# A change to a kernel

A Trainium2 kernel in raw Bass. Each change is traced through the code before it is run; then its result is given, and at the end why.

## The inputs

From the reference program:

~~~python
kernel_name = 'mk_seq_postln_d1_jaxref_r8_8279a6'
~~~

The reference program's inputs, by name, type and shape:

~~~text
L0_attn_hidden_states: float32 [8, 512, 256]
L0_attn_Wq: float32 [256, 256]
L0_attn_Wk: float32 [256, 256]
L0_attn_Wv: float32 [256, 256]
L0_attn_Wo: float32 [256, 256]
L0_attn_Wg1: float32 [8, 256]
L0_attn_Wg2: float32 [256, 8]
L0_attn_o_norm_weight: float32 [8]
L0_ffn_shared_w1: float32 [2, 256, 176]
L0_ffn_shared_b1: float32 [2, 176]
L0_ffn_shared_w2: float32 [2, 176, 256]
L0_ffn_shared_b2: float32 [2, 256]
L0_ffn_routed_w1: float32 [16, 256, 176]
L0_ffn_routed_b1: float32 [16, 176]
L0_ffn_routed_w2: float32 [16, 176, 256]
L0_ffn_routed_b2: float32 [16, 256]
L0_ffn_centroids: float32 [16, 256]
L0_ffn_bias: float32 [16]
~~~

## The kernel

This version passes the check below. Parts that the changes do not touch are left out, as marked.

~~~python
import struct
from contextlib import ExitStack
import concourse.bass as bass
from concourse import mybir
from concourse.alu_op_type import AluOpType as ALU
ACT = mybir.ActivationFunctionType
AX = mybir.AxisListType
F32 = mybir.dt.float32
F16 = mybir.dt.float16
BF16 = mybir.dt.bfloat16
I32 = mybir.dt.int32
P = 128
B, S, D = 8, 512, 256
H, HD = 32, 8
CHUNK, TOPK = 32, 4
NCH = S // CHUNK
NT = S // P
KT = D // P
CPT = P // CHUNK
KORDER = (0, 1, 3, 2)
HG = 4
NG = H // HG
SLOTS = 4
HW = 64
CR = SLOTS * HD
QW = D + D + D + HD
NE, NS, DF, KR = 16, 2, 176, 4
FS, FR = NS * DF, NE * DF
NSH = 3
CHUNKS = [(0, P), (P, P), (2 * P, FS - 2 * P)] + [(FS + P * i, P) for i in range(FR // P)]
NC = len(CHUNKS)
# ... lines 32 to 36 left out
UNIT = 2.0 ** 15
# ... lines 38 to 44 left out
SW = 1280
NU = 5
TU = NG * NU
RING = 2
PAIRS = ((0, 1, 0, 1, 0), (2, 1, 0, 2, 1), (0, 1, 2, 0, 1), (2, 0, 1, 2, 1))
BACK = ((2, 2, 2, 2, 2), (3, 3, 3, 3, 3), (3, 2, 4, 3, 3), (3, 3, 3, 3, 2))
C_FIRST, C_TOPK, C_MAX, C_BIAS = (0, 3), (3, 11), (11, 22), (22, 25)
# ... lines 52 to 59 left out
H_ID, H_IND, H_RST = 0, 128, 192
H_W = H_RST + H * CPT * (2 + 3 + 4)
G_ID, G_CQ, G_W = 0, 128, 384
ROW_G1 = 64
GRING = 4
R_SEL, R_MAX = CR, CR + NCH
UNITS2 = struct.unpack("f", struct.pack("ee", UNIT, UNIT))[0]
# ... lines 67 to 74 left out
def build(nc, xT_d, x_d, wa_d, wg2_d, wo_d, w1_d, w2_d, cent_d, b2_d, cf_d, ch_d, cg_d, out_d, gates_d, rows_d):
    with ExitStack() as ctx:
        def sb(name, shape, dt=F32):
            return ctx.enter_context(nc.sbuf_tensor(name, shape, dt))
        def sem(name):
            return ctx.enter_context(nc.semaphore(name))
        W1 = sb("W1", [P, 2, KT, FS + FR], F16)
        W2 = sb("W2", [P, 2, NC, D], F16)
        WA = sb("WA", [P, KT, QW])
# ... lines 84 to 87 left out
        CH = sb("CH", [P, H_W], F16)
        CG = sb("CG", [P, G_W], BF16)
        xT = sb("xT", [P, KT, S])
        UK = sb("UK", [P, 6144])
        UQ = sb("UQ", [P, HG * SW])
        EK = UK[:, 0:4096].bitcast(F16).rearrange("p (t h w) -> p t h w", t=NT, h=H)
        rot = UK[:, 4096:6144].rearrange("p (t c) -> p t c", t=NT)
        EQ = UQ[:, 0:4096].bitcast(F16).rearrange("p (t h w) -> p t h w", t=NT, h=H)
        PT = (UK[:, 0:HG * SW].rearrange("p (h w) -> p h w", h=HG),
              UQ[:, :].rearrange("p (h w) -> p h w", h=HG))
        ropeb = sb("ropeb", [P, 2 * D])
        KB = ropeb[:, :].rearrange("p (k d) -> p k d", k=KT)
# ... lines 100 to 102 left out
        qT = sb("qT", [P, KT, S])
# ... lines 104 to 118 left out
        CM = sb("CM", [P, H, SW // CHUNK])
# ... lines 120 to 128 left out
        x1n = sb("x1n", [P, NT, D])
# ... lines 130 to 139 left out
        g1T = sb("g1T", [P, D])[0:ROW_G1 + HD, :]
        gTp = GR[0:GP, 0:S // 2].bitcast(F16)
        B2 = GR[0:GP, S // 2:S].bitcast(F16).rearrange("p (e d) -> p e d", e=2)
        gF = sb("gF", [NE, S])
        gB = sb("gB", [P, GRING, S])
        hr = sb("hr", [P, 2, S])
        B2F = hr[0:GP, 0, 0:D]
# ... lines 147 to 153 stand in the diff
        sin = CF[:, C_SIN:C_SIN + 16].rearrange("p (t f) -> p t f", t=NT)
        avg = CF[:, C_AVG:C_AVG + CPT]
        bmask = CF[:, C_BM:C_BM + 16]
        gm_c = CF[:, C_GM:C_GM + 64].rearrange("p (t n) -> p t n", t=NT)
# ... lines 158 to 161 left out
        ind = CH[:, H_IND:H_IND + 64].rearrange("p (t n) -> p t n", t=NT)
        inner = (None,) + tuple(CH[:, H_RST + o:H_RST + o + H * CPT * n] for o, n in ((0, 2), (H * CPT * 2, 3), (H * CPT * 5, 4)))
        identb = CG[:, G_ID:G_ID + P]
        causal_q = CG[:, G_CQ:G_CQ + 2 * P]
# ... lines 166 to 169 left out
        s_one = sem("s_one")
        act_w = sem("act_w")
        dve_w = sem("dve_w")
        s_xT = sem("s_xT")
# ... lines 174 to 179 stand in the diff
        act_e = sem("act_e")
        pool_e = sem("pool_e")
        pe_qT = sem("pe_qT")
        act_qT = sem("act_qT")
        pe_km = sem("pe_km")
        dve_kb = sem("dve_kb")
# ... lines 186 to 201 left out
        pe_g1 = sem("pe_g1")
        act_g1 = sem("act_g1")
# ... lines 204 to 206 left out
        act_p = sem("act_p")
        pool_v = sem("pool_v")
        pool_p = sem("pool_p")
        pe_pv = sem("pe_pv")
# ... lines 211 to 217 left out
        dve_x1 = sem("dve_x1")
# ... lines 219 to 222 left out
        pe_rt = sem("pe_rt")
        act_rt = sem("act_rt")
        dve_g = sem("dve_g")
# ... lines 226 to 230 left out
        s_gB = [sem(f"s_gB{n}") for n in range(GRING)]
# ... lines 232 to 238 left out
        dve_out = sem("dve_out")
        def settled_wait(eng, which, count):
            if not isinstance(count, int):
                count = eng.to_reg(count)
                eng.wait_ge(s_one, 1)
            eng.wait_ge(which, count)
# ... lines 245 to 247 left out
        def _(sp):
            sp.sem_inc(s_out, 16)
            sp.dma_start(xT[:, :, :], xT_d[0:1].rearrange("o (k p) s -> p (o k) s", p=P)).then_inc(s_xT, 16)
            for dst, src in ((WA[:, :, :], wa_d.rearrange("(k p) n -> p k n", p=P)),
                             (CF[:, :], cf_d), (CH[:, :], ch_d), (CG[:, :], cg_d)):
                sp.dma_start(dst, src).then_inc(s_const, 16)
# ... lines 254 to 256 left out
            sp.dma_start(UK[:, 0:FS + FR], w1_v[0]).then_inc(s_w[0], 16)
            sp.dma_start(UQ[:, 0:FS + FR], w1_v[1]).then_inc(s_w[1], 16)
            for dst, src in ((WG2[0:HD, :], wg2_d), (WG2[ROW_G1:ROW_G1 + HD, :], wg2_d), (B2F, b2_d),
                             (WO[:, :, :], wo_d.rearrange("(k p) n -> p k n", p=P)),
                             (CENTF[:, :, :], cent_d.rearrange("(k p) n -> p k n", p=P))):
                sp.dma_start(dst, src).then_inc(s_small, 16)
            sp.dma_start(qf[:, 0:13 * D].rearrange("p (c n) -> p c n", n=D), w2_v[:, 0:13]).then_inc(s_w[2], 16)
            sp.dma_start(k0f[:, 0:12 * D].rearrange("p (c n) -> p c n", n=D), w2_v[:, 13:NC]).then_inc(s_w[3], 16)
            def load_xT(b):
                sp.dma_start(xT[:, :, :], xT_d[bass.ds(b, 1)].rearrange("o (k p) s -> p (o k) s", p=P)).then_inc(s_xT, 16)
            def load_x(b):
                settled_wait(sp, pool_v, (b + 1) * NG + 1)
                sp.dma_start(x[:, :, :], x_d[bass.ds(b, 1)].rearrange("o (t p) d -> p (o t) d", p=P)).then_inc(s_x, 16)
            def store(b):
                settled_wait(sp, dve_out, (b + 1) * NT)
                sp.dma_start(out_d[bass.ds(b, 1)].rearrange("o (t p) d -> p (o t) d", p=P), x1n[:, :, :]).then_inc(s_out, 16)
            def selection_out(b):
                for n in range(2):
                    sp.wait_ge(act_sel, 2 * b + n + 1)
                    sp.dma_start(rows_d[16 * n:16 * n + 16].rearrange("(q h) n s -> (h n) q s", q=2), stage_sel[n]).then_inc(s_sel, 16)
            def bias_rows(b):
                sp.wait_ge(s_sel, 32 * (b + 1))
                sp.wait_ge(pe_mx, (b + 1) * TU + 1)
                for e in range(2):
                    r = 64 * e + R_SEL
                    sp.dma_start(qET[r:r + NCH, :, :], rows_d.rearrange("(a e) n s -> e n a s", e=2)[e]).then_inc(s_rows, 16)
                sp.wait_ge(act_neg, 2 * (b + 1))
                for e in range(2):
                    r = 64 * e + R_MAX
                    sp.dma_start(qET[r:r + 1, :, :], negT[e::2, :]).then_inc(s_rows, 16)
            def spread_gates(m):
                sp.wait_ge(act_gF, m + 1)
# ... lines 289 to 294 stand in the diff
                    if g >= GRING:
                        sp.wait_ge(dve_h, g - GRING + 2)
                    for p0, p1, e in gate_pieces(c):
                        sp.dma_start(gB[p0:p1, g % GRING, :], gates_d[m % 2, e:e + 1, :].to_broadcast([p1 - p0, S])
                                     ).then_inc(s_gB[g % GRING], 16)
            sp.wait_ge(pe_g1, 1)
            load_xT(1)
            selection_out(0)
# ... lines 303 to 311 stand in the diff
                load_x(b)
            spread_gates(B - 1)
            store(B - 1)
            sp.wait_ge(s_out, 16 * B + 16)
        @block.tensor
        def _(pe):
            for credit in (pe_km, pe_gate, pe_mx, pe_oT):
                pe.sem_inc(credit, 1)
            pe.sem_inc(pe_y, 2)
            pe.sem_inc(pe_pv, 2)
            pe.wait_ge(s_const, 16 * N_CONST)
            def project_v(b, j):
# ... lines 324 to 331 stand in the diff
                                   start=(k == 0), stop=(k == KT - 1))
                mm.then_inc(pe_proj, 1)
            def project(b, first, last):
# ... lines 335 to 348 stand in the diff
                for m in range(KT):
                    for j in range(first, last):
                        mm = pe.transpose(PS[:, m, j * P:(j + 1) * P], rot[:, j, m * P:(m + 1) * P], ident)
                    if last == NT:
                        mm.then_inc(pe_qT, 1)
# ... lines 354 to 360 stand in the diff
            def chunk_gates(b):
# ... lines 362 to 369 stand in the diff
                for j in range(NT):
                    for pr in range(2):
                        mm = pe.transpose(PSH[:, bank, pr * S + j * P:pr * S + (j + 1) * P],
                                          E[:, j, bass.ds(g * HG + 2 * pr, 2), :].rearrange("p h w -> p (h w)"), identh)
                mm.then_inc(done, 1)
# ... lines 375 to 415 left out
            def x1_transpose(m):
                pe.wait_ge(dve_ln, (m + 1) * NT)
                for k in range(KT):
                    for j in range(NT):
                        mm = pe.transpose(PS[:, 4 + k, j * P:(j + 1) * P], x1n[:, j, k * P:(k + 1) * P], ident)
                    mm.then_inc(pe_x1T, 1)
            def router(m):
# ... lines 423 to 429 stand in the diff
                                       start=(n == 0), stop=(n == 3 * KT - 1))
                mm.then_inc(pe_rt, 1)
            def gate_rows(m):
                settled_wait(pe, dve_g, m + 1)
# ... lines 434 to 458 left out
            def down(m, c, slot, j):
# ... lines 460 to 462 left out
                for a, e in ((0, 0), (0, 1), (1, 0)):
                    last = isinstance(c, int) and c == NC - 1 and (a, e) == (1, 0)
                    mm = pe.matmul(PS[:, BK_Y + j // 2, (j % 2) * D:(j % 2 + 1) * D], hp[0:w, slot, a, j * P:(j + 1) * P],
                                   W2[0:w, e, bass.ds(c, 1), :].rearrange("p o n -> p (o n)"), start=False, stop=last,
                                   skip_group_check=True)
# ... lines 468 to 480 stand in the diff
                if m is not None:
                    router(m)
                    for part in range(3):
                        up(m, 0, part)
                chunk_gates(b)
# ... lines 486 to 493 stand in the diff
                    for j in range(NT):
                        down(m, 0, 0, j)
                    for j in range(NT):
                        down(m, 1, 1, j)
                if m is None:
                    pe.wait_ge(act_w, 6)
                    pe.wait_ge(dve_w, 7)
                pe.wait_ge(act_g1, b + 1)
                settled_wait(pe, dve_gm, b * 3 + 1)
                for i in range(NG // 2):
                    for u in range(2):
# ... lines 505 to 509 left out
                        if u == 0:
                            pe.wait_ge(pool_e, (b + 1) * NT + 1)
# ... lines 512 to 530 left out
                settled_wait(pe, dve_gm, (b + 1) * 3)
                for i in range(MAX_STEPS):
                    for u in range(MU):
                        if u == 1 and i == 0:
                            pe.wait_ge(act_kz, (b + 1) * NG + 1)
                            pe.wait_ge(act_eq, (b + 1) * NG + 1)
                        pe.wait_ge(dve_cm, b * TU + i * MU + u + 1)
# ... lines 538 to 577 left out
                def unit(g, gs, d):
                    pe.wait_ge(act_p, b * TU + g * NU + d + 1 + RING - BACK[gs][d])
# ... lines 580 to 582 left out
                def outputs(g, gs, n):
                    t = KORDER[n]
                    pe.wait_ge(pool_p, (b * NG + g) * NT + n + 1)
                    if n == 0:
                        pe.wait_ge(pool_v, b * NG + g + 1 + 1)
                        pe.wait_ge(dve_o, b * NG + g + 1)
# ... lines 589 to 592 left out
                    if n == NT - 1:
                        mm.then_inc(pe_pv, 1)
                def to_tokens(g):
                    n = b * NG + g
                    pe.wait_ge(dve_o, n + 1 + 1)
                    pe.wait_ge(dve_otok, n + 1)
                    for j in range(NT):
                        mm = pe.transpose(PS[:, BK_OT, j * P:(j + 1) * P], osb[:, j * P:(j + 1) * P], ident)
                    mm.then_inc(pe_oT, 1)
# ... lines 602 to 618 left out
                    for u in range(2):
                        group(i * 2 + 2 + u, 2 + u)
                if more:
                    pe.wait_ge(act_p, (b + 1) * TU + RING - 1)
                    project_v(b + 1, 0)
# ... lines 624 to 635 stand in the diff
                    if k:
                        pe.wait_ge(act_aT, b * KT + k)
                    for j in range(NT):
                        mm = pe.transpose(PS[:, BK_AT, j * P:(j + 1) * P], eg[:, j, k * P:(k + 1) * P], ident)
                    mm.then_inc(pe_aT, 1)
                def project_out(k):
                    pe.wait_ge(act_aT, b * KT + k + 1)
                    pe.wait_ge(dve_otok, (b + 1) * NG + 1)
                    for j in range(NT):
                        mm = pe.matmul(PS[:, 4 + j // 2, (j % 2) * D:(j % 2 + 1) * D], aT[:, k, j * P:(j + 1) * P],
                                       WO[:, k, :], start=(k == 0 and j % 2 == 0), stop=(k == KT - 1), skip_group_check=True)
# ... lines 647 to 663 stand in the diff
                turn(b, b - 1, True)
            turn(B - 1, B - 2, False)
            m = B - 1
            x1_transpose(m)
# ... lines 668 to 680 left out
        def _(act):
# ... lines 682 to 685 left out
            nc.scalar.activation(hr[:, 1, 0:1], CF[:, 0:1], ACT.Exp).then_inc(act_p, RING)
            for n in range(2):
                act.wait_ge(s_w[n], 16)
                nc.scalar.activation(W1[:, 0, n, :], (UK, UQ)[n][:, 0:FS + FR], ACT.Copy).then_inc(act_w, 1)
            def high_w2(n):
                c0, c1 = ((0, 13), (13, NC))[n]
                act.wait_ge(s_w[n + 2], 16)
                src = qf if n == 0 else kz[:, :, :].rearrange("p a s -> p (a s)").bitcast(F32)
                nc.scalar.activation(W2[:, 0, c0:c1, :].rearrange("p c n -> p (c n)"), src[:, 0:(c1 - c0) * D],
                                     ACT.Copy).then_inc(act_w, 1)
            def relu(m, c, slot):
# ... lines 697 to 700 left out
                nc.scalar.activation(hr[0:w, slot, :], PS[0:w, BK_H[c % 2], :], ACT.Relu, bias=bias).then_inc(act_h, 1)
            def high(m, c, slot):
# ... lines 703 to 705 left out
                else:
                    act.wait_ge(dve_h, m * (NC - NSH) + c - NSH + 2)
                act.wait_ge(pe_y, m * NC + c + 1)
                nc.scalar.activation(hp[0:w, slot, 0, :], hr[0:w, slot, :], ACT.Copy).then_inc(s_high, 1)
# ... lines 710 to 713 left out
            def x1T_parts(m):
                for k in range(KT):
                    act.wait_ge(pe_x1T, m * KT + k + 1)
                    if k == 0:
                        act.wait_ge(pe_y, m * NC + 2)
                    nc.scalar.activation(x1T[:, 0, k, :], PS[:, 4 + k, :], ACT.Copy).then_inc(act_x1T, 1)
# ... lines 720 to 723 left out
            def gate_rows(m):
# ... lines 725 to 727 left out
                nc.scalar.activation(gF[:, :], PS[0:NE, BK_Y, :], ACT.Copy).then_inc(act_gF, 1)
                act.wait_ge(pe_gT, m + 1)
                nc.scalar.activation(gTp, PSH[0:GP, BK_Y + 1, 0:S], ACT.Copy).then_inc(act_gT, 1)
            def stack_high(b, first, last):
                for j in range(first, last):
                    act.wait_ge(dve_rope, b * NT + j + 1)
                    if j == 0:
                        act.wait_ge(pe_pv, b * NG + 2)
                    for E, c0, s0, step in ((EQ, 0, 0, 1), (EK, D, 0, 2)):
                        src = rot[:, j, c0:c0 + D].rearrange("p (h d) -> p h d", h=H).unsqueeze(2).to_broadcast([P, H, 2, HD])
                        dst = E[:, j, :, 0:CR].rearrange("p h (s d) -> p h s d", s=SLOTS)[:, :, s0:s0 + step + 1:step, :]
                        nc.scalar.activation(dst, src, ACT.Copy).then_inc(act_e, 1)
            def turned(b, j):
                act.wait_ge(pe_proj, b * NT + j + 1)
                if j < 2:
                    act.wait_ge(pe_pv, b * NG + 1)
                t = PS[:, j, :].rearrange("p (h u f) -> p (h u) f", h=2 * H, u=2)
                o = rot[:, j, :].rearrange("p (h u f) -> p (h u) f", h=2 * H, u=2)
                w = ropew[:, j, :].rearrange("p (h u f) -> p (h u) f", h=2 * H, u=2)
                for f in range(HD // 2):
# ... lines 748 to 775 stand in the diff
                        n = b * NG + i * 2 + u
                        if m is not None:
                            c = i * 2 + C_TOPK[0] + u
                            relu(m, c, (C_TOPK[0] + u) % 2)
                        act.wait_ge(pe_ek, n + 1)
                        nc.scalar.activation(kz[:, bass.ds(i * 4 + u * 2, 2), :],
                                             PSH[:, 2, :].rearrange("p (a s) -> p a s", a=2), ACT.Copy).then_inc(act_kz, 1)
                        act.wait_ge(pe_eq, n + 1)
                        nc.scalar.activation(qET[:, bass.ds(i * 4 + u * 2, 2), :],
                                             PSH[:, 3, :].rearrange("p (a s) -> p a s", a=2), ACT.Copy).then_inc(act_eq, 1)
                        if m is not None:
                            high(m, c, (C_TOPK[0] + u) % 2)
                for i in range(0, MAX_STEPS):
                    for u in range(MC):
# ... lines 790 to 792 left out
                        if i == 0 and u in (1, 2):
                            act.wait_ge(pe_sel, 2 * b + u)
                            nc.scalar.activation(stage_sel[u - 1], PSH[:, BK_H[(c + 1) % 2], :].rearrange("p (q s) -> p q s", q=2),
                                                 ACT.Copy, scale=-OFF).then_inc(act_sel, 1)
# ... lines 797 to 802 left out
                def maxima(n):
                    act.wait_ge(pe_neg, 2 * b + n + 1)
                    s0, s1 = ((0, 3 * P), (3 * P, S))[n]
                    nc.scalar.activation(negT[:, s0:s1], PS[0:H, 2 + n, s0:s1], ACT.Copy, scale=1.0 / UNIT).then_inc(act_neg, 1)
# ... lines 807 to 818 left out
                def probabilities(g, gs):
                    for d in range(NU):
                        act.wait_ge(pe_sc, b * TU + g * NU + d + 1)
                        if d == 0:
                            act.wait_ge(pe_pv, b * NG + g + 1)
                        bank = (0, 2, BK_Y)[PAIRS[gs][d]]
                        src = PS[:, bank:bank + 2, :]
                        if d < HG:
                            o = 512 * (d // 2)
                            dst = PT[gs % 2][:, 2 * (d % 2):2 * (d % 2) + 2, o:o + 512]
                        else:
                            dst = PT[gs % 2].rearrange("p (a e) w -> p e a w", e=2)[:, :, :, 1024:SW]
                            src = src.rearrange("p e (a w) -> p e a w", a=2)
                        nc.scalar.activation(dst, src, ACT.Exp, scale=SCALE).then_inc(act_p, 1)
                probabilities(0, 0)
                probabilities(1, 1)
# ... lines 835 to 853 stand in the diff
            high_w2(1)
            act.wait_ge(s_small, 16 * N_SMALL)
            nc.scalar.activation(CENT[:, 0], CENTF[:, :, :], ACT.Copy).then_inc(act_w, 1)
            nc.scalar.activation(B2[:, 0, :], B2F, ACT.Copy).then_inc(act_w, 1)
# ... lines 858 to 870 left out
        def _(pool):
# ... lines 872 to 876 left out
            nc.gpsimd.memset(vst[:, :, :, :, HD:HD + 1], DENOM).then_inc(s_init, 1)
            pool.drain()
            pool.wait_ge(dve_w, 2)
            def low(m, c, slot):
                w = CHUNKS[c][1] if isinstance(c, int) else P
                pool.wait_ge(s_high, m * NC + c + 1)
# ... lines 883 to 903 stand in the diff
                        pool.drain()
                        for i in range(0, steps):
                            for u in range(n):
                                low(m, i * n + first + u, (first + u) % 2)
                    for c in range(*C_BIAS):
                        low(m, c, c % 2)
                def stage(g, gs):
                    settled_wait(pool, pe_pv, b * NG + g + 1)
                    vg = v[:, :, bass.ds(g * HG * HD, HG * HD)].rearrange("p t (h d) -> p t h d", h=HG)
                    nc.gpsimd.tensor_scalar(vst[:, gs % 2, :, :, 0:HD], vg, 1.0, 0.0, ALU.mult, ALU.add).then_inc(pool_v, 1)
                def causal(g, gs):
                    for n, t in enumerate(KORDER):
                        if n != 2:
                            settled_wait(pool, act_p, b * TU + g * NU + (2, HG, HG, NU)[n] + RING)
# ... lines 918 to 920 left out
                settled_wait(pool, act_v, (b + 1) * 2)
# ... lines 922 to 936 left out
        def _(dve):
            for credit in (dve_x1, dve_z, dve_o, dve_otok, dve_h):
                dve.sem_inc(credit, 1)
            dve.sem_inc(dve_cm, RING)
# ... lines 941 to 947 left out
            def low_w2(n):
                c0, c1 = ((0, 13), (13, NC))[n]
                dve.wait_ge(act_w, n + 3)
                src = qf if n == 0 else kz[:, :, :].rearrange("p a s -> p (a s)").bitcast(F32)
                nc.vector.tensor_tensor(W2[:, 1, c0:c1, :].rearrange("p c n -> p (c n)"), src[:, 0:(c1 - c0) * D],
                                        W2[:, 0, c0:c1, :].rearrange("p c n -> p (c n)"), ALU.subtract).then_inc(dve_w, 1)
# ... lines 954 to 956 left out
            def gated(m, c, slot, split=False):
# ... lines 958 to 960 left out
                nc.vector.tensor_tensor(hr[:, slot, :], hr[:, slot, :], gB[:, r, :], ALU.mult).then_inc(dve_h, 1)
# ... lines 962 to 965 left out
            def inverse_root(n, between=None):
                a, y, t, w, z = (buf[:, 0:n] for buf in (ms, ry, rt, rw, rz))
                link(nc.vector.tensor_scalar(y.bitcast(I32), a.bitcast(I32), -0.5, float(ROOT), ALU.mult, ALU.add))
                link(nc.vector.tensor_tensor(t, y, y, ALU.mult))
                link(nc.vector.tensor_tensor(t, t, a, ALU.mult))
                nc.vector.scalar_tensor_tensor(out=w, in0=t, scalar=QUAD[0][0], in1=t, op0=ALU.add, op1=ALU.mult)
                link(nc.vector.scalar_tensor_tensor(out=z, in0=t, scalar=QUAD[1][0], in1=t, op0=ALU.add, op1=ALU.mult))
                if between is not None:
# ... lines 974 to 980 stand in the diff
                for j in range(NT):
                    nc.vector.bn_aggr(mv[:, j, :], st6[:, j, :])
# ... lines 983 to 988 stand in the diff
            def x1T_parts(m):
                for k in range(KT):
                    dve.wait_ge(act_x1T, m * KT + k + 1)
                    nc.vector.tensor_tensor(x1T[:, 1, k, :], PS[:, 4 + k, :], x1T[:, 0, k, :], ALU.subtract).then_inc(dve_x1T, 1)
            def route(m):
# ... lines 994 to 1004 left out
                link(nc.vector.scalar_tensor_tensor(out=gat[:, :, :], in0=rrep[:, :, 0:NE], scalar=BIG, in1=sc[:, :, 0:NE],
                                                    op0=ALU.is_gt, op1=ALU.mult))
                link(nc.vector.tensor_reduce(gsum[:, :], gat[:, :, :], AX.X, ALU.add))
                link(nc.vector.tensor_scalar(gsum[:, :], gsum[:, :], 1e-8, None, ALU.max))
                link(nc.vector.reciprocal(gsum[:, :], gsum[:, :]))
# ... lines 1010 to 1023 stand in the diff
                    o = rot[:, j, :].rearrange("p (h u f) -> p h u f", h=2 * H, u=2)
                    w = (ropew[:, j, :] if b else ropeb[:, :]).rearrange("p (h u f) -> p h u f", h=2 * H, u=2)
                    if b:
                        dve.wait_ge(act_rope, (b - 1) * NT + j + 1)
                    else:
                        dve.wait_ge(pe_proj, b * NT + j + 1)
# ... lines 1030 to 1034 left out
                    nc.vector.tensor_tensor(o[:, :, 0, :], o[:, :, 0, :], w[:, :, 1, :], ALU.subtract)
                    nc.vector.tensor_tensor(o[:, :, 1, :], o[:, :, 1, :], w[:, :, 0, :], ALU.add).then_inc(dve_rope, 1)
                    dve.drain()
            def block_diagonal(b):
                dve.wait_ge(pe_km, b + 1 + 1)
# ... lines 1040 to 1046 stand in the diff
                if part == 0:
                    dve.wait_ge(pe_gate, b * 3 + j + 1)
                    nc.vector.tensor_tensor(gmask[:, :, 0:w], PS[:, bank, :].rearrange("p (h n) -> p h n", n=NCH)[:, :, 0:w],
                                            gm_c[:, j:j + 1, 0:w].to_broadcast([P, H, w]), ALU.add).then_inc(dve_gm, 1)
                    dve.drain()
                for h in range(part * H // 2, (part + 1) * H // 2):
                    nc.vector.max(top8[:, h, :], gmask[:, h, 0:w])
            def select(j, part):
                w = CPT * (j + 1)
                heads = lambda t: t.rearrange("p (h n) -> p h n", n=w)
                eq, under, count = (flag[:, n, 0:H * w] for n in range(3))
# ... lines 1058 to 1071 left out
                ins = link(nc.vector.tensor_tensor(cbias[:, j, :, 0:w], heads(under), heads(eq), ALU.add))
                if j == NT - 1:
                    ins.then_inc(dve_sel, 1)
            def turn(b, m, more):
# ... lines 1076 to 1083 left out
                else:
                    low_w2(1)
                    dve.wait_ge(act_w, 6)
                    nc.vector.tensor_tensor(CENT[:, 1], CENTF[:, :, :], CENT[:, 0], ALU.subtract).then_inc(dve_w, 1)
                    nc.vector.tensor_tensor(B2[:, 1, :], B2F, B2[:, 0, :], ALU.subtract).then_inc(dve_w, 1)
                    nc.vector.tensor_scalar(WO[:, :, :], WO[:, :, :], onw, None, ALU.mult).then_inc(dve_w, 1)
                waiting = iter(range(*C_TOPK) if m is not None else ())
                def gate_next():
                    for c in waiting:
                        gated(m, c, c % 2)
                        break
                best(b, 1, 3, 0)
# ... lines 1096 to 1101 stand in the diff
                    best(b, j, bank, 1)
                    gate_next()
                    select(j, 0)
                    gate_next()
                    select(j, 1)
                    gate_next()
                settled_wait(dve, pe_gate, (b + 1) * 3 + 1)
                for i in range(0, MAX_STEPS):
                    for u in range(MU):
                        dve.wait_ge(pe_mx, b * TU + i * MU + u + 1 + 1)
                        h0, d = (i * (NG // MAX_STEPS) + u // NU) * HG, u % NU
                        src = PS[:, 2 * (u % RING):2 * (u % RING) + 2, :].rearrange("p e (c k) -> p e c k", k=CHUNK)
                        if d < HG:
                            dst = CM[:, bass.ds(h0 + 2 * (d % 2), 2), 16 * (d // 2):16 * (d // 2) + 16]
                        else:
                            dst = CM[:, bass.ds(h0, HG), 32:40].rearrange("p (a e) c -> p e a c", e=2)
                            src = src.rearrange("p e (a c) k -> p e a c k", a=2)
                        nc.vector.tensor_reduce(dst, src, AX.X, ALU.max).then_inc(dve_cm, 1)
# ... lines 1120 to 1123 left out
                for j in range(NT):
                    w = CPT * (j + 1)
                    link(nc.vector.scalar_tensor_tensor(out=rep[:, :, 0:w], in0=cbias[:, j, :, 0:w], scalar=-OFF * UNIT,
                                                        in1=CM[:, :, MOFF[j] // CHUNK:MOFF[j] // CHUNK + w],
                                                        op0=ALU.mult, op1=ALU.add))
# ... lines 1129 to 1136 stand in the diff
                def keep(g, u):
                    dve.wait_ge(pe_oT, b * NG + g + 1 + 1)
                    nc.vector.tensor_copy(otok[:, :, u * HG:(u + 1) * HG, :],
                                          PS[:, BK_OT, :].rearrange("p (t h d) -> p t h d", t=NT, h=HG)[:, :, :, 0:HD + 1]
                                          ).then_inc(dve_otok, 1)
                def two_groups(i, last):
# ... lines 1143 to 1151 left out
                    inverse_root(NT * 2 * HG, None if last else lambda: copy_outputs(i * 2 + 2))
                    link(nc.vector.scalar_tensor_tensor(out=sq[:, :, :, 0:HD], in0=otok[:, :, :, 0:HD],
                                                        scalar=0.5 * HD ** 0.5 * LEAD,
                                                        in1=tok(ry).unsqueeze(3).to_broadcast([P, NT, 2 * HG, HD]),
                                                        op0=ALU.mult, op1=ALU.mult))
# ... lines 1157 to 1163 stand in the diff
                two_groups(NG // 2 - 1, True)
                if more:
                    rope(b + 1, 0, 2)
                if m is not None:
                    settled_wait(dve, s_out, 16 * m + 32)
                dve.wait_ge(s_x, 16 * b + 16)
                for i in range(2):
                    dve.wait_ge(pe_att, 2 * b + i + 1)
                    nc.vector.tensor_tensor(x1n[:, 2 * i:2 * i + 2, :].rearrange("p t d -> p (t d)"), PS[:, 4 + i, :],
                                            x[:, 2 * i:2 * i + 2, :].rearrange("p t d -> p (t d)"), ALU.add).then_inc(dve_x1, 1)
# ... lines 1174 to 1176 left out
            for n in range(2):
                dve.wait_ge(act_w, n + 1)
                nc.vector.tensor_tensor(W1[:, 1, n, :], (UK, UQ)[n][:, 0:FS + FR], W1[:, 0, n, :], ALU.subtract).then_inc(dve_w, 1)
# ... lines 1180 to 1249 left out
~~~

## The check

Each version is built for the chip and then run in the instruction-level simulator with its race detector on. The run must end, and the outputs must be finite and agree with the reference within bounds. A version can fail by a data race, a semaphore race, a deadlock, NaN or inf, wrong values, a read of memory that it has not written, or a refusal by the build. The simulator fills memory that was never written with NaN and refuses most reads of bytes that still belong to an earlier tile.

## Change 1, to the kernel above

~~~diff
--- before.py
+++ after.py
@@ -147,7 +147,8 @@
         hp = sb("hp", [P, 2, 2, S], F16)
         PS = ctx.enter_context(nc.psum_tensor("PS", [P, 8, 512], F32))
         PSH = PS[:, :, :].bitcast(F16)
-        BK_H, BK_Y = (4, 5), 6
+        BK_H, BK_Y, BK_G = (4, 5), 6, 2
+        KM = D
         BK_PV, BK_OT, BK_AT = 4, 5, 3
         ident = CF[:, C_ID:C_ID + P]
         cos = CF[:, C_COS:C_COS + 16].rearrange("p (t f) -> p t f", t=NT)
@@ -174,6 +175,7 @@
         s_x = sem("s_x")
         s_out = sem("s_out")
         pe_proj = sem("pe_proj")
+        pe_v = sem("pe_v")
         dve_rope = sem("dve_rope")
         act_rope = sem("act_rope")
         act_v = sem("act_v")
@@ -289,6 +291,9 @@
                 sp.dma_start(gates_d[m % 2], gF[:, :]).then_inc(s_gd, 16)
                 sp.wait_ge(s_gd, 16 * m + 16)
                 for c in range(NSH, NC):
+                    if m < B - 2 and c == NSH + GRING:
+                        sp.wait_ge(pe_g1, m + 2)
+                        load_xT(m + 2)
                     if m < B - 1 and c == C_MAX[0] + 7:
                         selection_out(m + 1)
                     g = m * (NC - NSH) + c - NSH
@@ -303,9 +308,6 @@
             bias_rows(0)
             load_x(0)
             for b in range(1, B):
-                if b < B - 1:
-                    sp.wait_ge(pe_g1, b + 1)
-                    load_xT(b + 1)
                 spread_gates(b - 1)
                 bias_rows(b)
                 store(b - 1)
@@ -324,8 +326,10 @@
                 if j == 0:
                     pe.wait_ge(s_xT, 16 * b + 16)
                 for k in range(KT):
-                    pe.matmul(PS[:, BK_Y + j // 2, (j % 2) * D:(j % 2 + 1) * D], xT[:, k, j * P:(j + 1) * P],
-                              WA[:, k, 2 * D:3 * D], start=(k == 0), stop=(k == KT - 1))
+                    mm = pe.matmul(PS[:, BK_Y + j // 2, (j % 2) * D:(j % 2 + 1) * D], xT[:, k, j * P:(j + 1) * P],
+                                   WA[:, k, 2 * D:3 * D], start=(k == 0), stop=(k == KT - 1))
+                if j % 2:
+                    mm.then_inc(pe_v, 1)
             def project_qk(b, j):
                 for k in range(KT):
                     mm = pe.matmul(PS[:, j, :], xT[:, k, j * P:(j + 1) * P], WA[:, k, 0:2 * D],
@@ -335,14 +339,10 @@
                 for j in range(first, last):
                     project_v(b, j)
                     project_qk(b, j)
-            def spare(bank, count):
-                for _ in range(count):
-                    pe.matmul(PS[:, bank, D:2 * D], identb, causal_q, start=True, stop=True)
             def rank_rows(b):
-                pe.wait_ge(act_v, 2 * b + 2)
                 for k in range(KT):
                     for r, t in ((0, 0), (ROW_G1, D)):
-                        mm = pe.matmul(PS[r:r + HD, BK_Y, 0:D], WA[:, k, 3 * D:QW], xT[:, k, t:t + D], start=(k == 0),
+                        mm = pe.matmul(PS[r:r + HD, BK_G, 0:D], WA[:, k, 3 * D:QW], xT[:, k, t:t + D], start=(k == 0),
                                        stop=(k == KT - 1), tile_position=(0, r))
                 mm.then_inc(pe_g1, 1)
             def transpose_q(b, first, last):
@@ -354,7 +354,7 @@
             def chunk_means(b, first, last):
                 for j in range(first, last):
                     for m in range(KT):
-                        mm = pe.matmul(PS[:, BK_Y + 1, D + m * NCH + j * CPT:D + m * NCH + (j + 1) * CPT],
+                        mm = pe.matmul(PS[:, BK_Y, KM + m * NCH + j * CPT:KM + m * NCH + (j + 1) * CPT],
                                        rot[:, j, D + m * P:D + (m + 1) * P], avg, start=True, stop=True)
                 if last == NT:
                     mm.then_inc(pe_km, 1)
@@ -362,8 +362,9 @@
                 pe.wait_ge(act_qT, (b + 1) * KT)
                 pe.wait_ge(dve_kb, (b + 1) * KT)
                 for j, bank in ((1, 3), (2, 0), (3, 1)):
+                    heads = lambda t: t.rearrange("p (h n) -> p h n", n=NCH)[:, :, 0:CPT * (j + 1)]
                     for m in range(KT):
-                        mm = pe.matmul(PS[:, bank, m * D:(m + 1) * D], qT[:, m, j * P:(j + 1) * P], KB[:, m, :],
+                        mm = pe.matmul(heads(PS[:, bank, m * D:(m + 1) * D]), qT[:, m, j * P:(j + 1) * P], heads(KB[:, m, :]),
                                        start=True, stop=True)
                     mm.then_inc(pe_gate, 1)
             def stack(E, bank, g, done):
@@ -423,7 +424,6 @@
                 pe.wait_ge(dve_z, 2 * m + 1)
                 pe.wait_ge(act_x1T, (m + 1) * KT)
                 pe.wait_ge(dve_x1T, (m + 1) * KT)
-                pe.wait_ge(act_g1, min(m + 2, B) if isinstance(m, int) else m + 2)
                 for j in range(NT):
                     for n, (k, a, c) in enumerate((k, a, c) for k in range(KT) for a, c in ((0, 0), (0, 1), (1, 0))):
                         mm = pe.matmul(PS[:, BK_Y, j * NE:(j + 1) * NE], x1T[:, a, k, j * P:(j + 1) * P], CENT[:, c, k, :],
@@ -468,13 +468,12 @@
                 if j == NT - 1:
                     mm.then_inc(pe_y, 1)
             def turn(b, m, more):
-                rank_rows(b)
+                if m is not None:
+                    x1_transpose(m)
                 pe.wait_ge(dve_rope, b * NT + 2)
                 transpose_q(b, 0, 2)
+                pe.wait_ge(act_v, 2 * b + 1)
                 chunk_means(b, 0, 2)
-                if m is not None:
-                    spare(0, 16)
-                    x1_transpose(m)
                 pe.wait_ge(dve_rope, (b + 1) * NT)
                 transpose_q(b, 2, NT)
                 chunk_means(b, 2, NT)
@@ -486,8 +485,10 @@
                 if m is not None:
                     for part in range(3):
                         up(m, 1, part)
-                    spare(2, 12)
+                    pe.wait_ge(act_v, 2 * b + 2)
                     gate_rows(m)
+                rank_rows(b)
+                if m is not None:
                     for part in range(3):
                         up(m, 2, part)
                     open_outputs(m)
@@ -624,12 +625,6 @@
                 to_tokens(NG - 2)
                 for t in range(NT):
                     outputs(NG - 1, NG - 1, t)
-                if more:
-                    pe.wait_ge(act_p, (b + 1) * TU + RING)
-                    project_v(b + 1, 1)
-                to_tokens(NG - 1)
-                if more:
-                    project_qk(b + 1, 0)
                 def heads_out(k):
                     pe.wait_ge(act_p, (b + 1) * TU + RING)
                     pe.wait_ge(dve_on, b * (NG // 2) + (k + 1) * NG // 4)
@@ -647,17 +642,19 @@
                         if j % 2 and k == KT - 1:
                             mm.then_inc(pe_att, 1)
                 heads_out(0)
+                to_tokens(NG - 1)
                 if more:
+                    project_qk(b + 1, 0)
                     project_qk(b + 1, 1)
-                    project_v(b + 1, 2)
+                    project_v(b + 1, 1)
+                heads_out(1)
                 project_out(0)
-                heads_out(1)
-                if more:
-                    project_v(b + 1, 3)
                 project_out(1)
                 if more:
                     project_qk(b + 1, 2)
                     project_qk(b + 1, 3)
+                    project_v(b + 1, 2)
+                    project_v(b + 1, 3)
             project(0, 0, NT)
             turn(0, None, True)
             for b in range(1, B - 1):
@@ -748,28 +745,30 @@
                     nc.scalar.activation(o[:, :, f], t[:, :, f], ACT.Copy, scale=cos[:, j, f:f + 1])
                     ins = nc.scalar.activation(w[:, :, f], t[:, :, f], ACT.Copy, scale=sin[:, j, f:f + 1])
                 ins.then_inc(act_rope, 1)
-            def copy_v(b):
-                for i in range(2):
-                    act.wait_ge(pe_proj, b * NT + (2, 3 if b else 4)[i])
-                    if i == 0:
-                        act.wait_ge(dve_x1, 2 * b + 1)
-                    nc.scalar.activation(v[:, 2 * i:2 * i + 2, :].rearrange("p t d -> p (t d)"), PS[:, BK_Y + i, :],
-                                         ACT.Copy).then_inc(act_v, 1)
+            def copy_v(b, i):
+                act.wait_ge(pe_v, 2 * b + i + 1)
+                act.wait_ge(dve_x1, 2 * b + 1)
+                nc.scalar.activation(v[:, 2 * i:2 * i + 2, :].rearrange("p t d -> p (t d)"), PS[:, BK_Y + i, :],
+                                     ACT.Copy).then_inc(act_v, 1)
+            def rank_copy(b):
+                act.wait_ge(pe_g1, b + 1)
+                nc.scalar.activation(g1T, PS[0:ROW_G1 + HD, BK_G, 0:D], ACT.Copy).then_inc(act_g1, 1)
             def turn(b, m, more):
-                act.wait_ge(pe_g1, b + 1)
-                nc.scalar.activation(g1T, PS[0:ROW_G1 + HD, BK_Y, 0:D], ACT.Copy).then_inc(act_g1, 1)
                 if m is not None:
                     x1T_parts(m)
+                    copy_v(b, 1)
+                stack_high(b, 2, 3)
                 for k in range(KT):
                     act.wait_ge(pe_qT, b * KT + k + 1)
                     nc.scalar.activation(qT[:, k, :], PS[:, k, :], ACT.Copy).then_inc(act_qT, 1)
                 if m is not None:
                     route(m)
-                stack_high(b, 2, NT)
-                if m is not None:
                     chunks(m, 0, 1)
+                stack_high(b, 3, NT)
                 if m is not None:
                     gate_rows(m)
+                rank_copy(b)
+                if m is not None:
                     chunks(m, 1, C_FIRST[1])
                 for i in range(0, NG // 2):
                     for u in range(2):
@@ -835,19 +834,21 @@
                 for i in range(0, NG // 2 - 1):
                     for u in range(2):
                         probabilities(i * 2 + 2 + u, 2 + u)
-                for k in range(KT):
-                    if more and k == 0:
-                        turned(b + 1, 0)
+                def heads_copy(k):
                     act.wait_ge(pe_aT, b * KT + k + 1)
                     nc.scalar.activation(aT[:, k, :], PS[:, BK_AT, :], ACT.Copy).then_inc(act_aT, 1)
-                    if more and k == 0:
-                        turned(b + 1, 1)
+                heads_copy(0)
+                if more:
+                    turned(b + 1, 0)
+                    turned(b + 1, 1)
+                heads_copy(1)
                 if more:
                     stack_high(b + 1, 0, 2)
-                    copy_v(b + 1)
+                    copy_v(b + 1, 0)
                     turned(b + 1, 2)
                     turned(b + 1, 3)
-            copy_v(0)
+            copy_v(0, 0)
+            copy_v(0, 1)
             high_w2(0)
             act.wait_ge(dve_w, 2)
             stack_high(0, 0, 2)
@@ -883,21 +884,37 @@
                 nc.gpsimd.tensor_tensor(hp[0:w, slot, 1, :], hr[0:w, slot, :], hp[0:w, slot, 0, :],
                                         ALU.subtract).then_inc(pool_hp, 1)
             def turn(b, m):
+                def stack_low(j, n):
+                    E, c0, hi, lo, step = ((EQ, 0, 0, 2, 1), (EK, D, 0, 1, 2))[n]
+                    pool.wait_ge(act_e, (b * NT + j) * 2 + n + 1)
+                    src = rot[:, j, c0:c0 + D].rearrange("p (h d) -> p h d", h=H).unsqueeze(2).to_broadcast([P, H, 2, HD])
+                    e4 = E[:, j, :, 0:CR].rearrange("p h (s d) -> p h s d", s=SLOTS)
+                    ins = nc.gpsimd.tensor_tensor(e4[:, :, lo:lo + step + 1:step, :], src,
+                                                  e4[:, :, hi:hi + step + 1:step, :], ALU.subtract)
+                    if n == 1:
+                        ins.then_inc(pool_e, 1)
+                settled_wait(pool, pe_pv, b * NG + 1)
+                nc.gpsimd.memset(EK[:, :, :, R_MAX:HW].bitcast(F32), UNITS2)
+                for j in range(NT):
+                    nc.gpsimd.tensor_scalar(EK[:, j, :, CR:CR + NCH], ind[:, j:j + 1, :].to_broadcast([P, H, NCH]),
+                                            1.0, 0.0, ALU.mult, ALU.add)
                 settled_wait(pool, pe_pv, b * NG + 2)
                 nc.gpsimd.memset(EQ[:, :, :, CR:HW].bitcast(F32), 0.0)
-                nc.gpsimd.memset(EK[:, :, :, R_MAX:HW].bitcast(F32), UNITS2)
-                for j in range(NT):
-                    nc.gpsimd.tensor_scalar(EK[:, j, :, CR:CR + NCH], ind[:, j:j + 1, :].to_broadcast([P, H, NCH]),
-                                            1.0, 0.0, ALU.mult, ALU.add)
-                    for n, (E, c0, hi, lo, step) in enumerate(((EQ, 0, 0, 2, 1), (EK, D, 0, 1, 2))):
-                        pool.wait_ge(act_e, (b * NT + j) * 2 + n + 1)
-                        src = rot[:, j, c0:c0 + D].rearrange("p (h d) -> p h d", h=H).unsqueeze(2).to_broadcast([P, H, 2, HD])
-                        e4 = E[:, j, :, 0:CR].rearrange("p h (s d) -> p h s d", s=SLOTS)
-                        ins = nc.gpsimd.tensor_tensor(e4[:, :, lo:lo + step + 1:step, :], src,
-                                                      e4[:, :, hi:hi + step + 1:step, :], ALU.subtract)
-                    ins.then_inc(pool_e, 1)
-                if m is not None:
-                    for c in range(*C_FIRST):
+                stack_low(0, 0)
+                stack_low(0, 1)
+                stack_low(1, 0)
+                if m is not None:
+                    pool.wait_ge(dve_rope, (b + 1) * NT)
+                stack_low(1, 1)
+                stack_low(2, 0)
+                stack_low(2, 1)
+                if m is not None:
+                    pool.wait_ge(dve_g, m + 1)
+                    low(m, 0, 0)
+                stack_low(3, 0)
+                stack_low(3, 1)
+                if m is not None:
+                    for c in range(1, C_FIRST[1]):
                         low(m, c, c % 2)
                     for (first, last), steps in ((C_TOPK, NG // 2), (C_MAX, MAX_STEPS)):
                         n = (last - first) // steps
@@ -974,7 +991,7 @@
                     between()
                 link(nc.vector.scalar_tensor_tensor(out=w, in0=w, scalar=QUAD[0][1], in1=y, op0=ALU.add, op1=ALU.mult))
                 link(nc.vector.scalar_tensor_tensor(out=y, in0=z, scalar=QUAD[1][1], in1=w, op0=ALU.add, op1=ALU.mult))
-            def layernorm(src, dst, done):
+            def layernorm(src, dst, done, between=None):
                 for j in range(NT):
                     nc.vector.bn_stats(st6[:, j, :], src[:, j, :])
                 dve.drain()
@@ -983,6 +1000,8 @@
                 dve.drain()
                 link(nc.vector.tensor_scalar(ms[:, 0:NT], mv[:, :, 1], 1e-5, LEAD ** -2, ALU.add, ALU.mult))
                 inverse_root(NT)
+                if between is not None:
+                    between()
                 for j in range(NT):
                     nc.vector.tensor_scalar(dst[:, j, :], src[:, j, :], mv[:, j, 0:1], ry[:, j:j + 1],
                                             ALU.subtract, ALU.mult).then_inc(done, 1)
@@ -1010,14 +1029,14 @@
                 link(nc.vector.tensor_tensor(gat[:, :, :], gat[:, :, :], gsum[:, :].unsqueeze(2).to_broadcast([P, NT, NE]), ALU.mult))
                 link(nc.vector.tensor_copy(gsp[:, :, 0:NE], gat[:, :, :]))
                 nc.vector.tensor_tensor(gsp[:, :, NE:2 * NE], gat[:, :, :], gsp[:, :, 0:NE], ALU.subtract).then_inc(dve_g, 1)
-            def finish(m):
+            def finish(m, between=None):
                 dve.wait_ge(pe_y, (m + 1) * NC + 2)
                 for i in range(2):
                     xs = x1n[:, 2 * i:2 * i + 2, :].rearrange("p t d -> p (t d)")
                     nc.vector.scalar_tensor_tensor(out=xs, in0=xs, scalar=2.0, in1=PS[:, BK_Y + i, :],
                                                    op0=ALU.mult, op1=ALU.add).then_inc(dve_z, 1)
                 dve.drain()
-                layernorm(x1n, x1n, dve_out)
+                layernorm(x1n, x1n, dve_out, between)
                 dve.drain()
             def rope(b, first, last):
                 for j in range(first, last):
@@ -1040,7 +1059,7 @@
                 for k in range(KT):
                     nc.vector.tensor_tensor(
                         KB[:, k, :].rearrange("p (h n) -> p h n", n=NCH),
-                        PS[:, BK_Y + 1, D + k * NCH:D + (k + 1) * NCH].unsqueeze(1).to_broadcast([P, 16, NCH]),
+                        PS[:, BK_Y, KM + k * NCH:KM + (k + 1) * NCH].unsqueeze(1).to_broadcast([P, 16, NCH]),
                         bmask.unsqueeze(2).to_broadcast([P, 16, NCH]), ALU.mult).then_inc(dve_kb, 1)
             def best(b, j, bank, part):
                 w = CPT * (j + 1)
@@ -1096,6 +1115,7 @@
                 best(b, 1, 3, 1)
                 select(1, 0)
                 select(1, 1)
+                gate_next()
                 for j, bank in ((2, 0), (3, 1)):
                     best(b, j, bank, 0)
                     gate_next()
@@ -1129,8 +1149,6 @@
                     link(nc.vector.tensor_reduce(negm[:, j, :], rep[:, :, 0:w], AX.X, ALU.max, negate=True).then_inc(dve_bias, 1))
                     if m is not None and j >= 1:
                         gated(m, C_BIAS[0] + j - 1, (C_BIAS[0] + j - 1) % 2)
-                if m is not None:
-                    finish(m)
                 def copy_outputs(g):
                     dve.wait_ge(pe_pv, b * NG + g + 1 + 2)
                     nc.vector.tensor_copy(osb[:, :], PS[:, BK_PV, :]).then_inc(dve_o, 1)
@@ -1157,7 +1175,10 @@
                     eg_4 = eg_i.rearrange("p t (h d) -> p t h d", d=HD)
                     link(nc.vector.scalar_tensor_tensor(out=eg_4, in0=eg_4, scalar=1.0, in1=sq[:, :, :, 0:HD],
                                                         op0=ALU.add, op1=ALU.mult).then_inc(dve_on, 1))
-                copy_outputs(0)
+                if m is not None:
+                    finish(m, lambda: copy_outputs(0))
+                else:
+                    copy_outputs(0)
                 dve.wait_ge(act_eg, b * 2 + 2)
                 for i in range(0, NG // 2 - 1):
                     two_groups(i, False)
~~~

### Trace

1. Hunks in order.
 - Constants: BK_G = 2, KM = D; new semaphore pe_v.
 - SP: load_xT(m+2) moves into spread_gates at c == 7, behind pe_g1 >= m+2.
 - PE: project_v increments pe_v on odd j; `spare` is gone; rank_rows writes bank 2 and loses its act_v wait; chunk_means goes to bank 6 columns 256 up; chunk_gates writes only 4(j+1) of each 16 columns; router loses its act_g1 wait; turn and its tail are reordered.
 - ACT: copy_v is split per half, rank_copy is new, heads_copy and turned are reordered.
 - Pool: EK fills come earlier, behind pe_pv b*NG+1; stack_low and low(m,0,0) are interleaved.
 - DVE: layernorm and finish take `between`; KB reads bank 6; one more gate_next; copy_outputs(0) moves into finish.

2. pe_v counts. project_v(b,1) gives 2b+1 and project_v(b,3) gives 2b+2. copy_v(b,i) waits 2b+i+1, which matches. For b=0, project(0,0,NT) gives both, and copy_v(0,0) and copy_v(0,1) follow. In project_v, j=0 and j=1 share bank 6, and `start=(k == 0)` at j=1 clears bits for the whole bank. j=0's group is complete by then, so its data stays.

3. Does PE overwrite bank 6 or 7 too early? project_v(b+1,0) stays after `act_p, (b+1)*TU + RING - 1`. The old project_v(b+1,1) stood behind `pe.wait_ge(act_p, (b + 1) * TU + RING)`; now it follows heads_out(0), which holds that same wait. Scores use banks (0,2,6) in pairs, and BACK keeps the count. For the last group gs=3, PAIRS ends (2,0,1,2,1): here bank = (0,2,BK_Y)[PAIRS], so index 1 is banks 2-3 and index 2 is banks 6-7. Units are: 0 on 6, 1 on 0, 2 on 2, 3 on 6, 4 on 2. Count (b+1)*TU+RING-1 covers unit 3, so bank 6 is free. Bank 2 needs the full count.

4. project_qk(b+1,0) writes bank 0, free after unit 1. project_qk(b+1,1) writes bank 1. j=2 and j=3 write banks 2 and 3; bank 3 is BK_AT. project_qk(b+1,3) comes after project_out(1), whose act_aT wait b*KT+2 shows heads_copy(1) has read bank 3. That closes.
 to_tokens(NG-1) writes BK_OT = 5 and project_out writes banks 4-5. project_out waits `dve_otok, (b + 1) * NG + 1`, which covers the read of bank 5.

5. Could the tail deadlock? heads_out(1) waits act_aT >= b*KT+1, met by heads_copy(0), the first ACT step. heads_out(0) precedes to_tokens(NG-1); its dve_on wait is b*4+2 for k=0, meaning groups 0-3, which DVE reaches without group 7. heads_out(1) needs dve_on b*4+4, so group 7 in otok; to_tokens(NG-1) is issued before it. turned(b+1,0) waits pe_proj, issued after to_tokens(NG-1) and before heads_out(1), so ACT's heads_copy(1) is not blocked. turned writes rot for j < 2 behind pe_pv b'*NG+1, which with the credit of 2 can leave the last group of the previous turn unfinished. At b'*NG groups done the count is b'*NG+2, so b'*NG+1 means seven groups done of the prior turn. rot lies at UK 4096:6144, and PT[0] at UK 0:5120 is used by even gs; group 7 uses UQ. Group 6 done frees UK.

6. Pool's EK fills now wait pe_pv >= b*NG+1, so group 6 of the prior turn is done. EK is UK 0:4096, and UK is read as PT only by even groups. Pool's causal masking and the act_p exponentials of group 6 precede its PE outputs. Closed for turns. For b=0 the count b*NG+1 = 1 is met by credit, and W1 staging sits in UK. `pool.wait_ge(dve_w, 2)` at the Pool start covers both low parts. For EQ, b*NG+2 is kept. k0f may alias kz; not touched.

7. stack_low values: act_e counts go EQ then EK per j, so (b*NT+j)*2+n+1 matches. rot is not written by Pool. e4 slot fields are 0:32, disjoint from the fills at 32:48 and R_MAX. pool_e counts 4 per turn, so the PE wait (b+1)*NT+1 (line with a hidden credit or +1) sees the same total.
 ACT's stack_high(b+1,0,2) waits `pe_pv, b*NG + 2` at j == 0, as before.

8. Does Pool's dve_rope wait or low(m,0,0) form a cycle? dve_rope (b+1)*NT comes from rope of tokens 2-3 at the start of DVE's turn. `pool.wait_ge(dve_g, m + 1)` comes from route on DVE, which precedes ACT's gate_rows. low(m,0,0) waits s_high m*NC+1, from chunks(m,0,1) on ACT. ACT order: x1T_parts, copy_v(b,1), stack_high(b,2,3), qT copies, route, chunks(m,0,1), stack_high(b,3). Pool's stack_low(2,1) needs stack_high(2), which precedes chunks. low(m,0,0) then precedes stack_low(3), with ACT waiting on Pool only for pool_hp m*NC+1, met by the credits and the earlier lows. high(m,0) waits pe_y m*NC+1, met by the credits and the earlier downs. ACT's route(m) needs pe_rt; router needs dve_z, x1T parts and pe_km ordering.

9. Bank 6 in turn(b). PE: x1_transpose(m) into banks 4-5 waits dve_ln; then transpose_q into banks 0-1, act_v 2b+1 (bank 6 v copied), then chunk_means into bank 6 columns 256:288. router writes bank 6 columns 0:64 with `start=(n == 0)`; start clears bits only, and chunk_means uses start and stop in one matmul, so its data survives. Does DVE's KB read of bank 6 meet a PE write of bank 6 by router? Same bank, same quadrants, PE write and DVE read: the Trainium skill's PSUM page says any two engines on one bank × quadrant at once collide. Router comes before chunk_gates, whose dve_kb wait comes later. The router lines that stay visible wait dve_z, act_x1T, dve_x1T. Formerly chunk means lay in bank 7 while router wrote bank 6, so no such wait was needed.

10. Does one of the router's waits imply block_diagonal done? dve_x1T is incremented by DVE's x1T_parts(m). If DVE runs block_diagonal(b) before x1T_parts(m), the wait orders it; the turn's lines 1076 to 1083 on DVE are left out. block_diagonal waits pe_km, and PE issues chunk_means before router, so the order rope, block_diagonal, x1T_parts is possible without deadlock; x1T_parts needs act_x1T, which ACT gives first. The printed lines do not settle it. The author put `x1_transpose` ahead of chunk_means, which suits DVE doing x1T_parts before the later rope, and ACT's qT copies of banks 0-1 come after.

11. If x1T_parts(m) comes first, what else orders it? ACT route reads bank 6 after pe_rt, no help. The second project half: `copy_v(b,1)` reads bank 7, not 6. So the deciding lines are hidden. DVE's rope for j=2,3 must finish for pe_km; x1T_parts may stand between rope and block_diagonal. The diff changes no DVE turn line there, and in the former PE order chunk_means(0,2) preceded x1_transpose, with the rest after; either DVE order worked.

12. rank_rows into bank 2. After chunk_gates (banks 3,0,1), up and gate_rows. Bank 2 was last written by project_qk(b,2), read by turned on ACT before act_rope, covered by dve_rope. PE stack follows on banks 2-3 of PSH; `pe.wait_ge(act_g1, b + 1)` stands before the stacks, so rank_copy has read bank 2. g1T feeds WG2 matmuls. xT: load_xT(m+2) waits pe_g1 >= m+2 = b+1 at b=m+1, and project_v/qk(b) precede rank_rows on PE. Closes.

13. SP cycle: spread_gates(b-1) now waits pe_g1 b+1 at c=7. GRING=4, so gates 3..6 are already issued; rank_rows follows gate_rows(m), which needs dve_g and stands behind the act_v wait. It then needs no gate 7. Closes.

14. chunk_gates narrowing: best reads `[:, :, 0:w]` with w = 4(j+1), the same columns. The output pattern is 3-D with 16 heads, legal. Later reads of unwritten columns do not occur.

15. finish with `between`: copy_outputs(0) is called inside layernorm after inverse_root and before the dst writes, so ry is untouched by osb. It waits pe_pv b*NG+3, group 0's output. Group 0 needs BK_PV 4, scores in banks 0 and 2. Unit 2 of group 0 is PAIRS[0]=(0,1,0,1,0), not bank 6; group 2 uses bank 6 and needs dve_z, given before `between`. PE outputs of group 0 wait dve_o credit. No cycle.

16. gate_next count: C_TOPK has 8 chunks; calls number 1+2*... = best(1), the new one, six in the loop, plus one: the total changes only timing of `waiting`. One call printed before the loop, or hidden, cannot exceed since the iterator stops; six plus the new one is seven plus the hidden line 1 gives eight.

17. Forecast: the riskiest new access is DVE's KB read of bank 6 beside the router's write, closed only if block_diagonal precedes x1T_parts in hidden lines. No other fault was met, and the reordering is consistent across engines, so a pass is likelier than a bank race.

Verdict before the run: it passes the check (chance of passing: 66 in 100).

### Result

The version failed with a data race.

~~~text
PsumBankConflict: PSUM bank conflict (core 0): DVE READ(PS) and the earlier PE WRITE(PS) both use PSUM bank 6, partitions 0-31, and nothing orders them: the earlier instruction is PE instruction #770 and engine DVE is only synchronized with PE instructions through #746.
Prior Instruction I-1671 :  PE Matmult out=[dt.float32@PS_set+3120:[[4096, 128], [1, 16]]] in=[dt.float16@CENT_set+16:[[64, 128], [1, 16]], dt.float16@x1T_set+1920:[[2048, 128], [1, 128]]] start_tensor_calc=False stop_tensor_calc=True tile_size=(128, 128) tile_position=(0, 0)  update:S[pe_rt]++1
Current Instruction I-16884 : DVE TensorTensor wait:S[pe_km]>=3 out=[dt.float32@ropeb_set:[[512, 128], [1, 256]]] in=[dt.float32@PS_set+3328:[[4096, 128], [0, 16], [1, 16]], dt.float32@CF_set+164:[[286, 128], [1, 16], [0, 16]]] op=AluOpType.mult  update:S[dve_kb]++1
~~~

## Trying a fix

Steps 9 to 11 found this: PE #770 is `router(0)` writing bank 6 (PS+3120, `pe_rt`); the DVE read at PS+3328 is `block_diagonal(1)`, with `pe_km>=3`, known to DVE only through #746. `router` needs `dve_kb` first; the wait in `chunk_gates` comes too late.

~~~diff
--- before.py
+++ after.py
@@ -479,4 +479,5 @@
                 chunk_means(b, 2, NT)
                 if m is not None:
+                    pe.wait_ge(dve_kb, (b + 1) * KT)
                     router(m)
                     for part in range(3):
~~~

The count (b+1)*KT covers both KB products, and ACT's later bank read behind `pe_rt` follows them too. `pe_km` is raised before the wait. Had DVE's `route` stood ahead of `block_diagonal`, it would likely have ordered DVE behind #770, so no cycle is expected. The last `router`, outside `turn`, gains no wait. The main risk is another bank or buffer hazard in the wide reordering, hidden by this first stop. Chance of passing: 77 in 100.

The patched version passed the check.

The run confirms that the wait on `dve_kb` before `router(m)` orders the bank 6 pair and closes no cycle; it was not run on a chip. This cures the fault and keeps the means in bank 6. The router's writes can no longer overlap the KB products. The forecast's last `router` call and DVE's order of `route` rest on left-out lines. A wait inside `router` would also do, with its count capped for the last batch.

## Why change 1 failed

Two engines must be ordered on one PSUM bank and quadrant even when their columns are disjoint. The Trainium skill's PSUM page says that a TensorE write and a VectorE read there collide when they overlap in time, with an error and bad data, so a chip could report that or read wrong means (not run). Before the change the means lay in bank 7, which `gate_rows` wrote only after `chunk_gates` had waited for `dve_kb`.

The trace in hindsight. Step 9 found the very pair and asked the right question. Step 10 then looked to `dve_x1T` for protection, which needs KB to be read before `x1T_parts`; step 11 left that order open, and step 17 turned it into a likely pass without proof.

The printed code leaned the other way. No printed router wait names `dve_kb`, and `x1_transpose(m)` was placed before the chunk means that raise `pe_km`, which suits `x1T_parts` running first. The message bears this out: with `block_diagonal` first, the router's wait on `dve_x1T` would have ordered its writes after the read of KB's input. The patched version supplies the wait whichever of the two DVE runs first.

Smaller slips: step 15 gives bank 6 first to group 2, but `PAIRS[1]` is (2, 1, 0, 2, 1), so group 1 uses it. Step 16 counts six `gate_next` calls in the loop; there are four for each of two tiles, eight, and the new one makes nine for eight chunks, the ninth doing nothing.

To carry over. When a change moves a PSUM result to another bank, list for its write every access to that bank, in the same quadrants, by an engine other than the one that writes it, and for its read every such access by an engine other than the one that reads it. For each, find a wait or a chain of waits that orders it before or after that write or read, even where the columns are disjoint. Where the deciding lines are left out, count the order as open.
